# A change to a kernel

A Trainium2 kernel in raw Bass. Each change is traced through the code before it is run; then its result is given, and at the end why.

## The inputs

From the reference program:

~~~python
kernel_name = 'mk_prb_d1_jaxref_r8_18aa20'
~~~

The reference program's inputs, by name, type and shape:

~~~text
L0_attn_x: float32 [2, 1024, 256]
L0_attn_wq_down: float32 [256, 192]
L0_attn_wq_nope: float32 [192, 2048]
L0_attn_wq_rope: float32 [192, 1024]
L0_attn_wkv_down: float32 [256, 64]
L0_attn_wv_up: float32 [64, 3072]
L0_attn_wk_nope: float32 [64, 2048]
L0_attn_wk_rope: float32 [64, 1024]
L0_attn_wo: float32 [3072, 256]
L0_ffn_gate_w: float32 [32, 256]
L0_ffn_w_gate_proj: float32 [32, 96, 256]
L0_ffn_w_up_proj: float32 [32, 96, 256]
L0_ffn_w_down_proj: float32 [32, 256, 96]
~~~

## The kernel

This version passes the check below. Parts that the changes do not touch are left out, as marked.

~~~python
import numpy as np
import concourse.bass as bass
import concourse.mybir as mybir
from contextlib import ExitStack
F32 = mybir.dt.float32
F32R = mybir.dt.float32r
BF16 = mybir.dt.bfloat16
ALU = mybir.AluOpType
ACT = mybir.ActivationFunctionType
AXX = mybir.AxisListType.X
B, T, C = 2, 1024, 256
N = B * T
H, DN, DR = 16, 128, 64
D = DN + DR
QR, KVR = 192, 64
E, I, TOPK = 32, 96, 8
P = 128
NT = N // P
CH = 512
NCH = N // CH
TPC = CH // P
PAIRS = H // 2
SCALE = 1.0 / D ** 0.5
EPS = 1e-5
MASKED = -float(2 ** 120)
IT = E * I // P
PAIRSWAP = [x ^ 1 for x in range(32)]
def ge(engine, semaphore, value):
    if not isinstance(value, int) or value > 0:
        engine.wait_ge(semaphore, value)
def tensors(nc, ctx, specs):
    return [ctx.enter_context(nc.sbuf_tensor(name, shape, dt)) for name, shape, dt in specs]
def fold_nope(nc, raw_a, out):
    qn = raw_a[:, 0:512].rearrange("p (e n) -> p e n", e=2)
    kn = raw_a[:, 512:640].rearrange("p (e n) -> p e n", e=2)
    for part in range(2):
        for at, e in ((0, 1), (64, 0)):
            mm = nc.tensor.matmul(out[:, part * P + at:part * P + at + 64], qn[:, e, part * P:(part + 1) * P],
                                  kn[:, e, :], start=True, stop=True)
    return mm
def prepare(nc, d, keep):
    ctx = ExitStack()
    with ctx:
        ident = keep["ident"]
        x, xn, wl, wkg, stats, mv, var, std, rinv, tmp = tensors(nc, ctx, [
            ("x", [P, NT, C], F32), ("xn", [P, NT, C], F32),
            ("wl", [P, 2, 3 * P], F32), ("wkg", [P, 2, KVR + E], F32),
            ("stats", [P, NT, 6], F32), ("mv", [P, NT, 2], F32), ("var", [P, NT], F32), ("std", [P, NT], F32),
            ("rinv", [P, NT], F32), ("rtmp", [P, NT], F32)])
        xT, = tensors(nc, ctx, [("xT", [P, 2, N], F32)])
        ps_t = [[ctx.enter_context(nc.psum_tensor(f"ps_t{h}{k}", [P, CH], F32)) for k in range(2)] for h in range(2)]
        ps_l = [ctx.enter_context(nc.psum_tensor(f"ps_l{k}", [P, CH], F32)) for k in range(3)]
# ... lines 53 to 58 stand in the diff
        latent_ready, natural_ready = sem("latent_ready"), sem("natural_ready")
        hi_copied, lo_done, ahead_loaded, xT_stored = sem("hi_copied"), sem("lo_done"), sem("ahead_loaded"), sem("xT_stored")
        block = ctx.enter_context(nc.Block())
        xv = d["x"].rearrange("(n p) c -> p n c", p=P)
        @block.sync
        def _(sp):
            for g in range(NCH):
                sp.dma_start(x[:, g * TPC:(g + 1) * TPC, :], xv[:, g * TPC:(g + 1) * TPC, :]).then_inc(x_loaded[g], 16)
# ... lines 67 to 73 stand in the diff
            sp.dma_start(keep["raw_b"][:, :], d["b"][0]).then_inc(ahead_loaded, 16)
            for g in range(NCH):
                sp.wait_ge(xT_ready, 2 * (g + 1))
# ... lines 77 to 80 left out
        def _(dve):
            def normalise(g):
                tiles = range(g * TPC, (g + 1) * TPC)
                q = slice(g * TPC, (g + 1) * TPC)
# ... lines 85 to 87 left out
                dve.wait_ge(stats_done, TPC * (g + 1))
                for t in tiles:
                    nc.vector.bn_aggr(mv[:, t, :], stats[:, t, :]).then_inc(aggregated, 1)
                dve.wait_ge(aggregated, TPC * (g + 1))
                nc.vector.tensor_scalar(var[:, q], mv[:, q, 1], EPS, None, ALU.add).then_inc(norm_step, 1)
# ... lines 93 to 99 left out
                nc.vector.tensor_scalar(tmp[:, q], tmp[:, q], -0.5, 1.5, ALU.mult, ALU.add).then_inc(norm_step, 1)
# ... lines 101 to 103 left out
                for t in tiles:
                    nc.vector.tensor_scalar(xn[:, t, :], x[:, t, :], mv[:, t, 0:1], rinv[:, t:t + 1],
                                            ALU.subtract, ALU.mult).then_inc(normed, 1)
            def low_parts(g):
# ... lines 108 to 110 left out
                for count, lo, ps, hi in (
# ... lines 112 to 117 left out
                    nc.vector.tensor_tensor(lo, ps, hi.bitcast(F32), ALU.subtract).then_inc(lo_done, 1)
# ... lines 119 to 138 left out
        def _(act):
            act.dma_start(ident[:, :], d["ident"]).then_inc(ident_loaded, 16)
            def root(g):
                act.wait_ge(norm_step, 6 * g + 1)
                nc.scalar.activation(std[:, g * TPC:(g + 1) * TPC], var[:, g * TPC:(g + 1) * TPC], ACT.Sqrt).then_inc(std_done, 1)
            def take_xT(g):
                act.wait_ge(transposed, 2 * TPC * (g + 1))
                for k in range(2):
                    nc.scalar.activation(xT[:, k, g * CH:(g + 1) * CH], ps_t[g % 2][k][:, :], ACT.Copy).then_inc(xT_ready, 1)
# ... lines 148 to 151 left out
            for g in range(NCH):
# ... lines 153 to 173 left out
                nat = ps_n[:, 0:TPC * (KVR + E)].rearrange("p (t n) -> p t n", t=TPC)
                nc.scalar.activation(keep["kvn"][:, g * TPC:(g + 1) * TPC, :], nat[:, :, 0:KVR], ACT.Copy).then_inc(hi_copied, 1)
                nc.scalar.activation(keep["logits"][:, g * TPC:(g + 1) * TPC, :], nat[:, :, KVR:KVR + E], ACT.Copy).then_inc(hi_copied, 1)
        @block.tensor
        def _(pe):
            pe.wait_ge(ident_loaded, 16)
            def turn(g):
                ge(pe, xT_ready, 2 * (g - 1))
                for j in range(TPC):
                    t = g * TPC + j
                    pe.wait_ge(normed, t + 1)
# ... lines 185 to 191 stand in the diff
                    turn(g + 1)
                pe.wait_ge(xT_ready, 2 * (g + 1))
                for m, lows in ((2, 3), (0, 4), (1, 5)):
                    ge(pe, lo_done, 5 * (g - 1) + lows if g else 0)
                    ge(pe, hi_copied, 7 * (g - 1) + lows if g else 0)
# ... lines 197 to 202 stand in the diff
                        mm = nc.tensor.matmul(ps_n[:, j * (KVR + E):(j + 1) * (KVR + E)], xT[:, k, (g * TPC + j) * P:(g * TPC + j + 1) * P],
                                              wkg[:, k, :], start=k == 0, stop=k == 1)
                mm.then_inc(natural_ready, 1)
                if g == 1:
# ... lines 207 to 209 left out
                    fold_nope(nc, keep["raw_a"], ps_t[0][0]).then_inc(folded, 1)
ROUND = 1024
UNITS = ROUND // CH
SLOTS = 3
UP_AT, DOWN_AT, TW = C, 2 * C, 3 * C
TURN_EXPERTS = SLOTS * P // I
assert TURN_EXPERTS * I == SLOTS * P and IT % SLOTS == 0
def load_routing(sp, d, to, slot, turn, loaded):
    for expert in range(slot * P // I, (slot * P + P - 1) // I + 1):
        first, end = max(0, expert * I - slot * P), min(P, (expert + 1) * I - slot * P)
        source = d["wT"][bass.ds(turn * TURN_EXPERTS + expert, 1), :].broadcast_to([end - first, ROUND])
# ... lines 221 to 227 stand in the diff
    for b in range(B):
        for name in STAGE:
            if (name in ("B", "WA") and b) or (first and b == 0 and name in ("Lp", "Yp0", "Yp1")):
                continue
            if last and (name == "WA" or (b and name in PROLOGUE)):
# ... lines 233 to 235 left out
FIRST, LATER, LAST = misc_order(first=True), misc_order(), misc_order(last=True)
AFTER_FIRST = len(PROLOGUE) + len(FIRST)
# ... lines 238 to 253 left out
def misc_predecessor(i, b, name):
    if b is None:
        at = PROLOGUE.index(name) - 2
        return (0, None, PROLOGUE[at]) if at >= 0 else None
    if isinstance(i, int) and i == 0:
        at = FIRST.index((b, name)) - 2
        return (0, *FIRST[at]) if at >= 0 else (0, None, PROLOGUE[at])
    at = (LAST if isinstance(i, int) and i == PAIRS - 1 else LATER).index((b, name)) - 2
# ... lines 262 to 276 left out
def pieces():
    got = [(e, t, 0, (t + 1) * P) for e in range(2) for t in range(TPC)]
    for t in range(TPC, 2 * TPC):
        for e in range(2):
            got += [(e, t, 0, CH), (e, t, CH, (t + 1) * P - CH)]
    return got
PIECES = pieces()
NP = len(PIECES)
# ... lines 285 to 290 stand in the diff
U = 2 * STEPS
TURNS = {1: (0, 1), 4: (2, 3)}
def is_first(i):
    return isinstance(i, int) and i == 0
def is_last(i, b=None):
    return isinstance(i, int) and i == PAIRS - 1 and b in (None, B - 1)
def attend(nc, d, keep):
    ctx = ExitStack()
    with ctx:
        khi, klo, kvn = keep["khi"], keep["klo"], keep["kvn"]
        qhi, qlo = ([[ctx.enter_context(nc.sbuf_tensor(f"q{w}{b}{e}", [P, T], F32R)) for e in range(2)] for b in range(B)]
# ... lines 302 to 304 left out
        rest, shifted, top, total = tensors(nc, ctx, [
            ("rest", [P, NT, E], F32), ("shifted", [P, NT, E], F32), ("top", [P, NT, 8], F32), ("total", [P, NT], F32)])
        logits, w2 = keep["logits"], keep["w2"]
# ... lines 308 to 316 left out
        bank = lambda name: ctx.enter_context(nc.psum_tensor(name, [P, CH], F32))
# ... lines 318 to 321 left out
        sem = lambda name: ctx.enter_context(nc.semaphore(name))
        a_loaded, b_loaded = sem("a_loaded"), sem("b_loaded")
        route_step, route_exp = sem("route_step"), sem("route_exp")
        scores_ready, exp_done, pv_done = sem("scores_ready"), sem("exp_done"), sem("pv_done")
        misc_ready = sem("misc_ready")
        piece_ready, piece_max, halves_joined = sem("piece_ready"), sem("piece_max"), sem("halves_joined")
        shift0_done, shift1_done = sem("shift0_done"), sem("shift1_done")
        a_split, b_split = keep["a_split"], sem("b_split")
        w_transposed, w_rows, w_stored = sem("w_transposed"), sem("w_rows"), sem("w_stored")
        rope_in, rope_sin, rope_sum = sem("rope_in"), sem("rope_sin"), sem("rope_sum")
        hi_done, latent_lo, rope_lo = sem("hi_done"), sem("latent_lo"), sem("rope_lo")
        sum_pool, sum_dve = sem("sum_pool"), sem("sum_dve")
        o_copied, rec_done, on_done, ohi_done, olo_done, y_added = (sem("o_copied"), sem("rec_done"), sem("on_done"),
# ... lines 335 to 388 left out
        def _(pe):
# ... lines 390 to 398 left out
            def fold_b(i, b):
# ... lines 400 to 402 left out
                def products(out):
                    for e in range(2):
                        for h in range(2):
                            mm = nc.tensor.matmul(out[64 * e:64 * e + 64, 0:C], vt[:, e, h, :], wo[:, e, h, :], start=h == 0, stop=h == 1)
                    return mm
                side(i, b, "B", products)
            def project(i, b, name, p, to_b):
# ... lines 410 to 418 left out
                def products(out):
                    for n, (w, x) in enumerate(passes):
                        mm = nc.tensor.matmul(out[:, :], w, x, start=n == 0, stop=n == len(passes) - 1)
                    return mm
                side(i, b, name, products)
            def piece(s, n, b):
                e, t, k0, keys = PIECES[n]
                ge(pe, piece_max, s * NP + n - 1)
                if n == 0:
                    pe.wait_ge(hi_done, s * 12 + 8)
                if n == 8:
                    pe.wait_ge(hi_done, s * 12 + 12)
                out = ps_m[n % 2]
                diagonal = k0 + keys == (t + 1) * P
                mm = nc.tensor.matmul(out[:, 0:keys], qhi[b][e][:, t * P:(t + 1) * P], khi[b][e][:, k0:k0 + keys],
                                      start=True, stop=not diagonal)
                if diagonal:
                    mm = nc.tensor.matmul(out[:, keys - P:keys], mask16[:, :], ident16[:, :], start=False, stop=True)
                mm.then_inc(piece_ready, 1)
# ... lines 438 to 444 stand in the diff
                if k == 0:
                    pe.wait_ge(shift0_done, s * 8 + 8)
                if k == TPC:
                    pe.wait_ge(shift1_done, s * 8 + 8)
                ge(pe, exp_done, u - 2)
# ... lines 450 to 467 left out
            def turn_weights(chunks):
                pe.wait_ge(route_step, 2 * NT + 6)
                pe.wait_ge(piece_max, B * PAIRS * NP)
                for g in chunks:
                    ge(pe, w_rows, g - 1)
                    for j in range(TPC):
                        mm = nc.tensor.transpose(ps_m[g % 2][0:E, j * P:(j + 1) * P], w2[:, g * TPC + j, :], ident[:, :])
                    mm.then_inc(w_transposed, 1)
            def row_sums(i, b, name, s, c):
                for e in range(2):
                    pe.wait_ge(*sums(s, c, 7 if c else 3, e))
                def products(out):
                    for e in range(2):
                        mm = nc.tensor.matmul(out[64 * e:64 * e + 64, :], ones[:, 0:64], first[:, c, e, :], start=True, stop=True)
# ... lines 482 to 492 left out
            def body(i):
                for b in range(B):
                    s = i * 2 + b
                    earlier = b == 1 or not is_first(i)
                    p = i + 1 if b else i
                    for k in range(STEPS):
                        def side_work(half):
                            for name in SIDE.get((k, half), ()):
# ... lines 501 to 505 left out
                                elif name == "Lp":
                                    if earlier:
                                        row_sums(i, b, name, s - 1, 1)
                                elif name == "L0":
                                    row_sums(i, b, name, s, 0)
                                elif name[:2] == "Yp":
                                    if earlier:
                                        project_out(i, b, name, s - 1, 1, int(name[2]))
                                elif name[0] == "Y":
                                    project_out(i, b, name, s, 0, int(name[1]))
# ... lines 516 to 521 stand in the diff
                        maxima(0)
                        side_work(0)
                        scores(s, b, k, 1)
                        maxima(1)
                        if k:
                            values(s, b, k - 1)
                        elif earlier:
                            values(s - 1, 1 - b, STEPS - 1)
                        maxima(2)
                        side_work(1)
                        maxima(3)
                        if is_last(i, b) and k in TURNS:
# ... lines 534 to 540 stand in the diff
            values(s, 1, STEPS - 1)
            n = BEFORE_LAST + len(LAST)
            for e in range(2):
                pe.wait_ge(*sums(s, 1, 7, e))
            pe.wait_ge(y_added, s * 4 + 2)
            for e in range(2):
                mm = nc.tensor.matmul(ps_x[n % 2][64 * e:64 * e + 64, :], ones[:, 0:64], first[:, 1, e, :], start=True, stop=True)
            mm.then_inc(misc_ready, 1)
# ... lines 549 to 555 left out
        def _(act):
# ... lines 557 to 571 left out
            def first_free(i, b, c):
                if c == 0:
                    if b == 1:
                        act.wait_ge(misc_ready, misc(i, 0, "L0")[0] + 1)
                    elif not is_first(i):
                        act.wait_ge(misc_ready, misc(i, 0, "QR0")[0] - 2)
                elif b == 1 or not is_first(i):
                    act.wait_ge(misc_ready, misc(i, b, "Lp")[0] + 1)
            def latent_hi(i, b, c, to_b):
# ... lines 581 to 583 left out
                nc.scalar.activation(qhi[to_b][1][0:64, cs], ps_x[x][0:64, :], ACT.Copy).then_inc(hi_done, 1)
                nc.scalar.activation(qhi[to_b][0][64:P, cs], ps_x[x][64:P, :], ACT.Copy).then_inc(hi_done, 1)
            def rope_hi(s, c, to_b):
                cs = slice(c * CH, (c + 1) * CH)
                for g, to in ((2 * c, qhi), (2 * c + 1, khi)):
                    act.wait_ge(rope_sum, s * 4 + g + 1)
                    nc.scalar.activation(to[to_b][0][0:64, cs], t1[0:64, g, :], ACT.Copy).then_inc(hi_done, 1)
                    nc.scalar.activation(to[to_b][1][64:P, cs], t1[64:P, g, :], ACT.Copy).then_inc(hi_done, 1)
            def shift_matrix(s, c):
                if c == 0:
                    act.wait_ge(piece_max, s * NP + 8)
# ... lines 595 to 612 left out
            def body(i):
                for b in range(B):
                    s = i * 2 + b
                    earlier = b == 1 or not is_first(i)
                    for k in range(STEPS):
                        if k in (0, TPC):
                            first_free(i, b, k // TPC)
                        exponent(s, k, 0)
                        if k == 3 and not is_last(i, b):
                            latent_hi(i, b, 0, 1 - b)
# ... lines 623 to 629 stand in the diff
                                latent_hi(i, b, 1, 1 - b)
                                rope_hi(s + 1, 0, 1 - b)
                            if earlier:
                                last = misc(i, 0, "Y1")[0] if b else misc(i, 0, "QR0")[0] - 1
# ... lines 634 to 636 left out
                        if k == 5 and not is_last(i, b):
                            rope_hi(s + 1, 1, 1 - b)
                        if k == 7:
                            out_hi(s, 0, misc(i, b, "Yp1")[0] if earlier else None)
                        if k == 8 and not is_last(i, b):
                            shift_matrix(s + 1, 0)
                        if is_last(i, b) and k - 1 in TURNS:
                            for g in TURNS[k - 1]:
                                act.wait_ge(rope_lo, 8 * B * PAIRS)
                                act.wait_ge(w_transposed, g + 1)
                                nc.scalar.activation(wst[:, g * CH:(g + 1) * CH], ps_m[g % 2][0:E, :], ACT.Copy).then_inc(w_rows, 1)
                        if is_last(i, b) and k in (6, 7):
                            act.wait_ge(keep["xT_loaded"], 16)
                            nc.scalar.activation(keep["xhi"][k - 6][:, 0:ROUND], keep["xtf"][:, k - 6, :], ACT.Copy).then_inc(keep["x_hi"], 1)
# ... lines 651 to 663 stand in the diff
            copy_out(s, 1)
            out_hi(s, 1, BEFORE_LAST + len(LAST) - 1)
        @block.vector
        def _(dve):
            def rope_products(i, b, name, g, s):
                n, x = misc(i, b, name)
                c = g // 2
                ge(dve, rope_lo, (s - 1) * 8 + 2 * g + 2)
# ... lines 672 to 674 left out
            def latent_low(i, b, c, s, to_b):
                _, x = misc(i, b, f"QL{c}")
                cs = slice(c * CH, (c + 1) * CH)
                dve.wait_ge(hi_done, s * 12 + 2 * c + 2)
                nc.vector.tensor_tensor(qlo[to_b][1][0:64, cs], ps_x[x][0:64, :], qhi[to_b][1][0:64, cs].bitcast(F32),
                                        ALU.subtract).then_inc(latent_lo, 1)
                nc.vector.tensor_tensor(qlo[to_b][0][64:P, cs], ps_x[x][64:P, :], qhi[to_b][0][64:P, cs].bitcast(F32),
                                        ALU.subtract).then_inc(latent_lo, 1)
            def split_a(i, b, p):
# ... lines 684 to 689 left out
                nc.vector.tensor_tensor(rlo[:, :], raw_a[:, 640:1024], rhi[:, :].bitcast(F32), ALU.subtract).then_inc(a_split, 1)
                nc.vector.tensor_tensor(llo[:, :], ps_x[x][:, 0:256], lhi[:, :].bitcast(F32), ALU.subtract).then_inc(a_split, 1)
            def split_b(i, b):
# ... lines 693 to 696 left out
                nc.vector.tensor_tensor(blo[:, :], ps_x[x][:, 0:256], bhi[:, :].bitcast(F32), ALU.subtract).then_inc(b_split, 1)
            def join_halves(s):
                dve.wait_ge(piece_max, s * NP + NP)
                ge(dve, shift1_done, s * 8)
                nc.vector.tensor_tensor(nm1c[:, :], nm1[:, 0, :], nm1[:, 1, :], ALU.min).then_inc(halves_joined, 1)
            def maximum(s, n):
                e, t, k0, keys = PIECES[n]
                dve.wait_ge(piece_ready, s * NP + n + 1)
                if n == 0:
                    ge(dve, shift0_done, s * 8)
                if n == 8:
                    ge(dve, halves_joined, s)
                col = e * TPC + t % TPC
                to = nm0[:, col:col + 1] if t < TPC else nm1[:, int(k0 > 0), col:col + 1]
                nc.vector.tensor_reduce(out=to, in_=ps_m[n % 2][:, 0:keys], axis=AXX, op=ALU.max, negate=True).then_inc(piece_max, 1)
            def add_probs(s, k):
# ... lines 713 to 718 left out
                nc.vector.tensor_tensor(first[:, c, 0, off:], first[:, c, 0, off:], probs(k, 0), ALU.add).then_inc(sum_dve, 1)
            def normalise(n, x, s, c):
# ... lines 721 to 725 left out
                ge(dve, olo_done, s * 2 + c)
                nc.vector.tensor_tensor(on[:, :], oe[:, :], rec[:, :], ALU.mult).then_inc(on_done, 1)
            def add_out(n, x, s, b, c, m):
                dve.wait_ge(misc_ready, n + 1)
                ge(dve, y_added, s * 4 + 2 * c + m - 4)
                at = slice(b * T + c * CH, b * T + (c + 1) * CH)
                nc.vector.tensor_tensor(yacc[:, m, at], yacc[:, m, at], ps_x[x][:, :], ALU.add).then_inc(y_added, 1)
            def rope(i, b, c, s):
                for g, name in ((2 * c, f"QR{c}"), (2 * c + 1, f"KR{c}")):
                    rope_products(i, b, name, g, s)
            def body(i):
                for b in range(B):
# ... lines 738 to 744 stand in the diff
                        if k == 2 and earlier:
                            normalise(*misc(i, b, "Lp"), s - 1, 1)
                        if k in (3, 4) and not is_last(i, b):
# ... lines 748 to 756 stand in the diff
                                if k in (5, 6) and earlier:
                                    add_out(*misc(i, b, f"Yp{k - 5}"), s - 1, 1 - b, 1, k - 5)
                                if k == 7 and b == 0 and not is_last(i):
# ... lines 760 to 777 stand in the diff
                dve.wait_ge(route_step, 2 * NT + 2)
                dve.wait_ge(route_exp, 1)
                nc.vector.tensor_tensor(rest[:, :, :], rest[:, :, :], shifted[:, :, :], ALU.mult).then_inc(route_step, 1)
                dve.wait_ge(route_step, 2 * NT + 3)
                nc.vector.tensor_reduce(out=total[:, :], in_=rest[:, :, :], axis=AXX, op=ALU.add).then_inc(route_step, 1)
                dve.wait_ge(route_step, 2 * NT + 4)
                nc.vector.reciprocal(total[:, :], total[:, :]).then_inc(route_step, 1)
                dve.wait_ge(route_step, 2 * NT + 5)
                nc.vector.tensor_tensor(w2[:, :, :], rest[:, :, :], total[:, :].rearrange("p (n o) -> p n o", o=1).broadcast_to([P, NT, E]),
# ... lines 787 to 795 stand in the diff
            n = BEFORE_LAST + len(LAST)
            normalise(n, n % 2, s, 1)
            for m in range(2):
                add_out(n + 1 + m, (n + 1 + m) % 2, s, 1, 1, m)
        @block.gpsimd
        def _(pool):
            def rope_sum_of(s, g):
                c = g // 2
                pool.wait_ge(rope_in, s * 8 + 2 * g + 2)
                nc.gpsimd.tensor_tensor(sh[:, g, :], sh[:, g, :], sinv[:, c * CH:(c + 1) * CH], ALU.mult).then_inc(rope_sin, 1)
                pool.wait_ge(rope_sin, s * 4 + g + 1)
                nc.gpsimd.tensor_tensor(t1[:, g, :], t1[:, g, :], sh[:, g, :], ALU.add).then_inc(rope_sum, 1)
            def rope_low(s, g, to_b, before):
                c = g // 2
                cs = slice(c * CH, (c + 1) * CH)
                hi, lo = (khi, klo) if g % 2 else (qhi, qlo)
                pool.wait_ge(*before)
                pool.wait_ge(rope_sum, s * 4 + g + 1)
                pool.wait_ge(hi_done, s * 12 + 4 + 2 * (g + 1))
                for e, rows in ((0, slice(0, 64)), (1, slice(64, P))):
                    ge(pool, rope_lo, s * 8 + 2 * g + e)
                    nc.gpsimd.tensor_tensor(lo[to_b][e][rows, cs], t1[rows, g, :], hi[to_b][e][rows, cs].bitcast(F32),
                                            ALU.subtract).then_inc(rope_lo, 1)
                pool.wait_ge(rope_lo, s * 8 + 2 * g + 2)
            def add_probs(s, k):
# ... lines 821 to 826 left out
                nc.gpsimd.tensor_tensor(first[:, c, 1, off:], first[:, c, 1, off:], probs(k, 1), ALU.add).then_inc(sum_pool, 1)
            def out_low(s, c):
                pool.wait_ge(ohi_done, s * 2 + c + 1)
                nc.gpsimd.tensor_tensor(olo[:, :], on[:, :], ohi[:, :].bitcast(F32), ALU.subtract).then_inc(olo_done, 1)
            def body(i):
                for b in range(B):
                    s = i * 2 + b
                    earlier = b == 1 or not is_first(i)
# ... lines 835 to 843 left out
                    for k in range(TPC + 1, STEPS):
# ... lines 845 to 848 left out
                        else:
                            before = sums(s, 1, k - TPC, 1)
                        if is_last(i, b) and k in (8, 9):
                            pool.wait_ge(keep["x_hi"], k - 7)
                            nc.gpsimd.tensor_tensor(keep["xlo"][k - 8][:, 0:ROUND], keep["xtf"][:, k - 8, :],
                                                    keep["xhi"][k - 8][:, 0:ROUND].bitcast(F32), ALU.subtract).then_inc(keep["x_lo"], 1)
                        if is_last(i, b) and k == 10:
                            pool.wait_ge(keep["expert_hi"], 1)
                            nc.gpsimd.tensor_tensor(keep["wlo"][0], keep["raw"][0], keep["whi"][0].bitcast(F32),
# ... lines 858 to 867 stand in the diff
    ctx = ExitStack()
    with ctx:
        yacc, w2, ident = keep["yacc"], keep["w2"], keep["ident"]
        xtf, xhi, xlo = (keep[name] for name in ("xtf", "xhi", "xlo"))
        raw, whi, wlo, routing = (list(keep[name]) for name in ("raw", "whi", "wlo", "routing"))
        for held, name, width, dt in ((raw, "raw", TW, F32), (whi, "whi", TW, F32R), (wlo, "wlo", TW, F32R),
                                      (routing, "routing", ROUND, F32)):
            for q in range(len(held), SLOTS):
                held.append(ctx.enter_context(nc.sbuf_tensor(f"{name}{q}", [P, width], dt))[:, :])
        xres, yout = tensors(nc, ctx, [
            ("xres", [P, NT, C], F32), ("yout", [P, NT, C], F32)])
        gs, hf, hh, hl = tensors(nc, ctx, [
# ... lines 880 to 886 stand in the diff
        x_hi, x_lo, expert_hi, expert_lo = (keep[n] for n in ("x_hi", "x_lo", "expert_hi", "expert_lo"))
        gate_ready, up_ready, silu_done, gated, h_done, h_hi, h_lo, down_done = (
            sem("gate_ready"), sem("up_ready"), sem("silu_done"), sem("gated"), sem("h_done"),
            sem("h_hi"), sem("h_lo"), sem("down_done"))
        y_summed, y_transposed, y_final, stored = sem("y_summed"), sem("y_transposed"), sem("y_final"), sem("stored")
        block = ctx.enter_context(nc.Block())
        UR = IT * UNITS
        ROUNDS = N // ROUND
        TR = ROUND // P
# ... lines 896 to 902 left out
        def _(sp):
# ... lines 904 to 907 left out
            for r in range(ROUNDS):
                def body(i):
                    for q in range(SLOTS):
                        sp.wait_ge(expert_lo, i * SLOTS + (r * IT + q + 1))
                        sp.dma_start(raw[q], d["e"][i * SLOTS + (q + SLOTS)]).then_inc(w_loaded[q], 16)
                        if not isinstance(i, int) or r or q:
                            before = (q - 1) % SLOTS
                            sp.wait_ge(gated, i * (SLOTS * UNITS) + (r * UR + q * UNITS))
                            load_routing(sp, d, routing[before], before, i + (r * (IT // SLOTS) + (q > 0)), routing_loaded[before])
                    if isinstance(i, int) and r + 1 < ROUNDS:
                        sp.wait_ge(x_lo, 2 * (r + 1))
                        sp.dma_start(xtf[:, :, :], d["xT"][:, :, (r + 1) * ROUND:(r + 2) * ROUND]).then_inc(x_loaded, 16)
                        sp.dma_start(xres[:, :, :], xv).then_inc(res_loaded, 16)
                    if isinstance(i, int) and r:
                        sp.wait_ge(y_final, r * TR)
                        sp.dma_start(ov[:, (r - 1) * TR:r * TR, :], yout[:, (r - 1) * TR:r * TR, :]).then_inc(stored, 16)
                tiles_loop(sp, body)
            at = (ROUNDS - 1) * TR
            for half in range(2):
                tiles = slice(at + half * (TR // 2), at + (half + 1) * (TR // 2))
                sp.wait_ge(y_final, tiles.stop)
                sp.dma_start(ov[:, tiles, :], yout[:, tiles, :]).then_inc(stored, 16)
            sp.wait_ge(stored, 16 * (ROUNDS + 1))
            for q in range(SLOTS):
                sp.wait_ge(w_loaded[q], 16 * (1 + ROUNDS * (IT // SLOTS)))
                sp.wait_ge(routing_loaded[q], ROUTED * ((q < SLOTS - 1) + ROUNDS * (IT // SLOTS)))
        @block.tensor
        def _(pe):
# ... lines 936 to 955 stand in the diff
                pe.wait_ge(x_lo, 2 * r + 2)
                def body(i):
                    for q in range(SLOTS):
                        for c in range(UNITS):
                            n = i * (SLOTS * UNITS) + (r * UR + q * UNITS + c)
                            tokens = slice((r * UNITS + c) * CH, (r * UNITS + c + 1) * CH)
                            if c == 0:
                                pe.wait_ge(expert_lo, i * SLOTS + (r * IT + q + 1))
                            ge(pe, silu_done, n)
                            for out_ps, w0, done in ((ps_g, 0, gate_ready), (ps_u, UP_AT, up_ready)):
                                if done is up_ready:
                                    ge(pe, h_done, n)
                                for k in range(2):
# ... lines 969 to 971 left out
                                    mm = nc.tensor.matmul(out_ps[:, :], wlo[q][:, cols], xhi[k][:, tokens], start=False, stop=k == 1)
                                mm.then_inc(done, 1)
                            if c:
                                down(r, i, q, c - 1, isinstance(i, int) and q == 0)
                            elif q:
# ... lines 977 to 987 stand in the diff
                act.wait_ge(x_loaded, 16 * (r + 1))
                for k in range(2):
                    nc.scalar.activation(xhi[k][:, r * ROUND:(r + 1) * ROUND], xtf[:, k, :], ACT.Copy).then_inc(x_hi, 1)
            def split_weights(turn, q, n):
                act.wait_ge(w_loaded[q], turn * 16 + 16)
                ge(act, down_done, n * UNITS - UNITS * (SLOTS - 1))
                nc.scalar.activation(whi[q], raw[q], ACT.Copy).then_inc(expert_hi, 1)
            for r in range(ROUNDS):
                def body(i):
                    for q in range(SLOTS):
                        for c in range(UNITS):
# ... lines 999 to 1001 left out
                            nc.scalar.activation(gs[:, c, :], ps_g[:, :], ACT.Silu).then_inc(silu_done, 1)
# ... lines 1003 to 1006 left out
                    if isinstance(i, int) and r + 1 < ROUNDS:
# ... lines 1008 to 1010 left out
        def _(dve):
            def split_x(r):
                for k in range(2):
                    dve.wait_ge(x_hi, 2 * r + k + 1)
                    at = slice(r * ROUND, (r + 1) * ROUND)
                    nc.vector.tensor_tensor(xlo[k][:, at], xtf[:, k, :], xhi[k][:, at].bitcast(F32), ALU.subtract).then_inc(x_lo, 1)
# ... lines 1017 to 1029 stand in the diff
                        for c in range(UNITS):
                            n = i * (SLOTS * UNITS) + (r * UR + q * UNITS + c)
                            dve.wait_ge(silu_done, n + 1)
                            dve.wait_ge(routing_loaded[q], i * ROUTED + (r * (IT // SLOTS) + 1) * ROUTED)
# ... lines 1034 to 1036 left out
                            ge(dve, h_lo, n - 1)
                            nc.vector.tensor_tensor(hf[:, c, :], gs[:, c, :], ps_u[:, :], ALU.mult).then_inc(h_done, 1)
                            if c == 0:
                                split_weights((q + 1) % SLOTS, i * SLOTS + (r * IT + q + 1))
# ... lines 1041 to 1054 stand in the diff
                def body(i):
                    for q in range(SLOTS):
                        for c in range(UNITS):
                            n = i * (SLOTS * UNITS) + (r * UR + q * UNITS + c)
                            pool.wait_ge(h_hi, n + 1)
                            ge(pool, down_done, n - 1)
                            nc.gpsimd.tensor_tensor(hl[:, c, :], hf[:, c, :], hh[:, c, :].bitcast(F32), ALU.subtract).then_inc(h_lo, 1)
                tiles_loop(pool, body)
def build(nc, d, out):
    ctx = ExitStack()
    with ctx:
# ... lines 1066 to 1078 left out
        keep["routing_loaded"] = [ctx.enter_context(nc.semaphore(f"routing_loaded{q}")) for q in range(SLOTS)]
        keep["w_loaded"] = [ctx.enter_context(nc.semaphore(f"w_loaded{q}")) for q in range(SLOTS)]
# ... lines 1081 to 1093 left out
def laid_out(inputs):
# ... lines 1095 to 1097 left out
    wkg = np.concatenate([wkvd, g["L0_ffn_gate_w"].T], axis=1)
# ... lines 1099 to 1135 left out
def kernel(**inputs):
# ... lines 1137 to 1141 left out
    d["xT"] = nc.dram_tensor("xT_scratch", [P, 2, N], F32, kind="Internal").ap()
# ... lines 1143 to 1147 left out
~~~

## The check

Each version is built for the chip and then run in the instruction-level simulator with its race detector on. The run must end, and the outputs must be finite and agree with the reference within bounds. A version can fail by a data race, a semaphore race, a deadlock, NaN or inf, wrong values, a read of memory that it has not written, or a refusal by the build. The simulator fills memory that was never written with NaN and refuses most reads of bytes that still belong to an earlier tile.

## Change 1, to the kernel above

~~~diff
--- before.py
+++ after.py
@@ -53,6 +53,7 @@
         ps_n = ctx.enter_context(nc.psum_tensor("ps_n", [P, CH], F32))
         sem = lambda name: ctx.enter_context(nc.semaphore(name))
         x_loaded = [sem(f"x_loaded{g}") for g in range(NCH)]
+        wkg_loaded = sem("wkg_loaded")
         y_zeroed, ident_loaded, consts16_done, folded = sem("y_zeroed"), sem("ident_loaded"), sem("consts16_done"), sem("folded")
         weights_loaded, stats_done, aggregated, norm_step = sem("weights_loaded"), sem("stats_done"), sem("aggregated"), sem("norm_step")
         std_done, normed, transposed, xT_ready = sem("std_done"), sem("normed"), sem("transposed"), sem("xT_ready")
@@ -67,7 +68,7 @@
                 if g == 0:
                     sp.dma_start(wl[:, :, :], d["wl"]).then_inc(weights_loaded, 16)
                 if g == 1:
-                    sp.dma_start(wkg[:, :, :], d["wkg"]).then_inc(weights_loaded, 16)
+                    sp.dma_start(wkg[:, :, :], d["wkg"]).then_inc(wkg_loaded, 16)
             for name, to in (("cos", keep["cosv"]), ("sin", keep["sinv"]), ("ones", keep["ones"]), ("mask", keep["raw_mask"])):
                 sp.dma_start(to[:, :], d[name]).then_inc(ahead_loaded, 16)
             sp.dma_start(keep["raw_a"][:, :], d["a"][0]).then_inc(ahead_loaded, 16)
@@ -185,7 +186,7 @@
                     for k in range(2):
                         nc.tensor.transpose(ps_t[g % 2][k][:, j * P:(j + 1) * P], xn[:, t, k * P:(k + 1) * P], ident[:, :]).then_inc(transposed, 1)
             turn(0)
-            pe.wait_ge(weights_loaded, 32)
+            pe.wait_ge(weights_loaded, 16)
             for g in range(NCH):
                 s = slice(g * CH, (g + 1) * CH)
                 if g + 1 < NCH - 1:
@@ -197,6 +198,7 @@
                     for k in range(2):
                         mm = nc.tensor.matmul(ps_l[m][:, :], wl[:, k, m * P:(m + 1) * P], xT[:, k, s], start=k == 0, stop=k == 1)
                     mm.then_inc(latent_ready, 1)
+                pe.wait_ge(wkg_loaded, 16)
                 ge(pe, hi_copied, 7 * g)
                 for j in range(TPC):
                     for k in range(2):
@@ -221,7 +223,7 @@
         sp.dma_start(to[first:end, :], source).then_inc(loaded, 16)
 ROUTED = 16 * 2
 STEPS = 12
-PROLOGUE = ["QR0", "KR0", "QR1", "KR1", "QL0", "QL1"]
+PROLOGUE = ["QR0", "KR0", "QL0", "QR1", "KR1", "QL1"]
 STAGE = ["QR0", "KR0", "QR1", "KR1", "Lp", "QL0", "QL1", "L0", "Yp0", "Yp1", "B", "WA", "Y0", "Y1"]
 def misc_order(first=False, last=False):
     got = []
@@ -285,6 +287,10 @@
 PIECE_AT = dict(zip([(5, 2), (5, 3)] + [(k, n) for k in (6, 7, 8, 9) for n in range(4)] + [(k, n) for k in (10, 11) for n in range(3)],
                     range(NP)))
 assert len(PIECE_AT) == NP
+OWN_AT = [(1, n) for n in (0, 1, 3, 3)] + [(k, n) for k in (2, 3) for n in (0, 0, 1, 2, 2, 3)]
+def own_pieces(k, slot):
+    return [2 * TPC + n for n, at in enumerate(OWN_AT) if at == (k, slot)]
+assert len(OWN_AT) == NP - 2 * TPC
 SIDE = {(0, 0): ["QR0"], (0, 1): ["KR0"], (1, 0): ["QR1"], (1, 1): ["KR1"], (2, 0): ["Lp"], (2, 1): ["QL0"], (3, 1): ["QL1"],
         (4, 1): ["L0"], (5, 1): ["Yp0"], (6, 1): ["Yp1"], (7, 0): ["B"], (7, 1): ["WA"], (10, 0): ["Y0"], (10, 1): ["Y1"]}
 assert [x for at in sorted(SIDE) for x in SIDE[at]] == STAGE
@@ -438,7 +444,12 @@
             def scores(s, b, k, e):
                 c, j, off, diagonal = step_of(k)
                 u = s * U + 2 * k + e
-                if k == 0 and e == 0:
+                started = not isinstance(s, int) or s > 0
+                if k == 0 and e == 0 and not started:
+                    pe.wait_ge(hi_done, 8)
+                    pe.wait_ge(latent_lo, 2)
+                    pe.wait_ge(rope_lo, 4)
+                if k == (0 if started else TPC) and e == 0:
                     pe.wait_ge(hi_done, s * 12 + 12)
                     pe.wait_ge(latent_lo, s * 4 + 4)
                     pe.wait_ge(rope_lo, s * 8 + 8)
@@ -516,6 +527,9 @@
                                 else:
                                     project(i, b, name, p, 1 - b)
                         def maxima(slot):
+                            if is_first(i) and b == 0:
+                                for n in own_pieces(k, slot):
+                                    piece(0, n, 0)
                             if (k, slot) in PIECE_AT and not is_last(i, b):
                                 piece(s + 1, PIECE_AT[k, slot], 1 - b)
                         scores(s, b, k, 0)
@@ -534,7 +548,7 @@
                             turn_weights(TURNS[k])
             for name in PROLOGUE:
                 project(0, None, name, 0, 0)
-            for n in range(NP):
+            for n in range(2 * TPC):
                 piece(0, n, 0)
             pairs_loop(pe, body)
             s = 2 * PAIRS - 1
@@ -623,7 +637,9 @@
                         exponent(s, k, 1)
                         if k == 0 and earlier:
                             copy_out(s - 1, 1)
-                        if k == 1:
+                        if k == 0 and b == 0 and is_first(i):
+                            rope_hi(0, 1, 0)
+                        if k == (1 if earlier else 3):
                             shift_matrix(s, 1)
                         if k == 3:
                             if not is_last(i, b):
@@ -651,13 +667,12 @@
                         if is_last(i, b) and k == 8:
                             act.wait_ge(keep["w_loaded"][0], 16)
                             nc.scalar.activation(keep["whi"][0], keep["raw"][0], ACT.Copy).then_inc(keep["expert_hi"], 1)
-                        if k == 6 and b == 0 and not earlier:
+                        if k == 9 and b == 0 and not earlier:
                             act.wait_ge(route_step, NT + 1)
                             nc.scalar.activation(shifted[:, :, :], shifted[:, :, :], ACT.Exp).then_inc(route_exp, 1)
             for c in range(2):
                 latent_hi(0, None, c, 0)
-            for c in range(2):
-                rope_hi(0, c, 0)
+            rope_hi(0, 0, 0)
             shift_matrix(0, 0)
             pairs_loop(act, body)
             s = 2 * PAIRS - 1
@@ -738,7 +753,7 @@
                     s = i * 2 + b
                     earlier = b == 1 or not is_first(i)
                     for k in range(STEPS):
-                        if k == 0:
+                        if k == 0 and earlier:
                             join_halves(s)
                         if k < 2 and not is_last(i, b):
                             rope(i, b, k, s + 1)
@@ -748,9 +763,12 @@
                             latent_low(i, b, k - 3, s + 1, 1 - b)
                         if k == 7 and b == 0:
                             split_b(i, b)
-                        if k == 4 and is_first(i):
-                            route_weights() if b else route_choice()
+                        if k == 4 and b and is_first(i):
+                            route_weights()
                         for slot in range(4):
+                            if not earlier:
+                                for n in own_pieces(k, slot):
+                                    maximum(0, n)
                             if (k, slot) in PIECE_AT and not is_last(i, b):
                                 maximum(s + 1, PIECE_AT[k, slot])
                             if slot == 2:
@@ -760,18 +778,25 @@
                                     split_a(i, b, i + 1)
                             if k == 10 and slot in (0, 2):
                                 add_out(*misc(i, b, f"Y{slot // 2}"), s, b, 0, slot // 2)
+                        if k == 3 and not earlier:
+                            join_halves(s)
                         if k % TPC or k > TPC:
                             add_probs(s, k)
                         if k == 4:
                             normalise(*misc(i, b, "L0"), s, 0)
-            def route_choice():
-                for t in range(NT):
-                    nc.vector.max(top[:, t, :], logits[:, t, :]).then_inc(route_step, 1)
-                dve.wait_ge(route_step, NT)
-                nc.vector.tensor_tensor(shifted[:, :, :], logits[:, :, :], top[:, :, 0:1].broadcast_to([P, NT, E]),
-                                        ALU.subtract).then_inc(route_step, 1)
-                for t in range(NT):
-                    nc.vector.match_replace(rest[:, t, :], top[:, t, :], logits[:, t, :], MASKED * 64).then_inc(route_step, 1)
+                        if k in (6, 7, 8) and b == 0 and is_first(i):
+                            route_choice(k - 6)
+            def route_choice(part):
+                if part == 0:
+                    for t in range(NT):
+                        nc.vector.max(top[:, t, :], logits[:, t, :]).then_inc(route_step, 1)
+                elif part == 1:
+                    dve.wait_ge(route_step, NT)
+                    nc.vector.tensor_tensor(shifted[:, :, :], logits[:, :, :], top[:, :, 0:1].broadcast_to([P, NT, E]),
+                                            ALU.subtract).then_inc(route_step, 1)
+                else:
+                    for t in range(NT):
+                        nc.vector.match_replace(rest[:, t, :], top[:, t, :], logits[:, t, :], MASKED * 64).then_inc(route_step, 1)
             def route_weights():
                 dve.wait_ge(route_step, 2 * NT + 1)
                 nc.vector.tensor_tensor(rest[:, :, :], rest[:, :, :], logits[:, :, :], ALU.not_equal).then_inc(route_step, 1)
@@ -787,9 +812,8 @@
                                         ALU.mult).then_inc(route_step, 1)
             for c in range(2):
                 rope(0, None, c, 0)
-            for c in range(2):
                 latent_low(0, None, c, 0, 0)
-            for n in range(NP):
+            for n in range(2 * TPC):
                 maximum(0, n)
             pairs_loop(dve, body)
             s = 2 * PAIRS - 1
@@ -858,10 +882,11 @@
                                                     ALU.subtract).then_inc(keep["expert_lo"], 1)
                         if k in (5, 6, 8, 9) and not is_last(i, b):
                             rope_low(s + 1, k - 5 if k < 7 else k - 6, 1 - b, before)
-            for g in range(4):
-                rope_sum_of(0, g)
-            for g in range(4):
-                rope_low(0, g, 0, (rope_sum, 4))
+            for c in range(2):
+                for g in (2 * c, 2 * c + 1):
+                    rope_sum_of(0, g)
+                for g in (2 * c, 2 * c + 1):
+                    rope_low(0, g, 0, (rope_sum, 2 * c + 2))
             pairs_loop(pool, body)
             out_low(2 * PAIRS - 1, 1)
 def mix(nc, d, keep, out):
@@ -880,7 +905,7 @@
             ("gs", [P, 2, CH], F32), ("hf", [P, 2, CH], F32), ("hh", [P, 2, CH], F32R), ("hl", [P, 2, CH], F32R)])
         bank = lambda name: ctx.enter_context(nc.psum_tensor(name, [P, CH], F32))
         ps_y = [[bank(f"ps_y{m}{c}") for c in range(UNITS)] for m in range(2)]
-        ps_g, ps_u, ps_t = bank("ps_g"), bank("ps_u"), bank("ps_tr")
+        ps_g, ps_u, ps_t = bank("ps_g"), bank("ps_u"), [bank(f"ps_tr{k}") for k in range(2)]
         sem = lambda name: ctx.enter_context(nc.semaphore(name))
         x_loaded, res_loaded, w_loaded = keep["xT_loaded"], sem("res_loaded"), keep["w_loaded"]
         routing_loaded = keep["routing_loaded"]
@@ -936,20 +961,19 @@
             def down(r, i, q, c, first):
                 pe.wait_ge(h_lo, i * (SLOTS * UNITS) + (r * UR + q * UNITS + c + 1))
                 if first:
-                    ge(pe, y_summed, r * 4)
+                    ge(pe, y_summed, (r - 1) * 4 + 2 * c + 2 if r else 0)
                 for m in range(2):
                     cols = slice(DOWN_AT + m * P, DOWN_AT + (m + 1) * P)
                     nc.tensor.matmul(ps_y[m][c][:, :], whi[q][:, cols], hh[:, c, :], start=first, stop=False, skip_group_check=True)
                     nc.tensor.matmul(ps_y[m][c][:, :], whi[q][:, cols], hl[:, c, :], start=False, stop=False, skip_group_check=True)
                     mm = nc.tensor.matmul(ps_y[m][c][:, :], wlo[q][:, cols], hh[:, c, :], start=False, stop=True, skip_group_check=True)
                 mm.then_inc(down_done, 1)
-            def turn_back(r):
-                for t in range(TR):
-                    if t % 2 == 0:
-                        pe.wait_ge(y_summed, r * 4 + 2 * (t // TPC) + 2)
-                        ge(pe, y_final, r * TR + t)
+            def turn_back(r, c):
+                pe.wait_ge(y_summed, r * 4 + 2 * c + 2)
+                for t in range(c * TPC, (c + 1) * TPC):
+                    ge(pe, y_final, r * TR + t - t % 2 - 2)
                     for m in range(2):
-                        mm = nc.tensor.transpose(ps_t[:, (t % 2) * C + m * P:(t % 2) * C + (m + 1) * P],
+                        mm = nc.tensor.transpose(ps_t[t // 2 % 2][:, (t % 2) * C + m * P:(t % 2) * C + (m + 1) * P],
                                                  yacc[:, m, r * ROUND + t * P:r * ROUND + (t + 1) * P], ident[:, :])
                     mm.then_inc(y_transposed, 1)
             for r in range(ROUNDS):
@@ -977,11 +1001,15 @@
                                 down(r, i, q - 1, UNITS - 1, isinstance(i, int) and q == 1)
                             elif not isinstance(i, int):
                                 down(r, i - 1, SLOTS - 1, UNITS - 1, False)
+                            elif r:
+                                down(r - 1, IT // SLOTS - 1, SLOTS - 1, UNITS - 1, False)
                     if isinstance(i, int) and r:
-                        turn_back(r - 1)
+                        for c in range(UNITS):
+                            turn_back(r - 1, c)
                 tiles_loop(pe, body)
-                down(r, IT // SLOTS - 1, SLOTS - 1, UNITS - 1, False)
-            turn_back(ROUNDS - 1)
+            turn_back(ROUNDS - 1, 0)
+            down(ROUNDS - 1, IT // SLOTS - 1, SLOTS - 1, UNITS - 1, False)
+            turn_back(ROUNDS - 1, 1)
         @block.scalar
         def _(act):
             def split_x(r):
@@ -1017,13 +1045,13 @@
             def split_weights(q, n):
                 dve.wait_ge(expert_hi, n + 1)
                 nc.vector.tensor_tensor(wlo[q], raw[q], whi[q].bitcast(F32), ALU.subtract).then_inc(expert_lo, 1)
-            def add_residual(r):
+            def add_residual(r, c):
                 dve.wait_ge(res_loaded, 16)
-                for t in range(0, TR, 2):
+                for t in range(c * TPC, (c + 1) * TPC, 2):
                     dve.wait_ge(y_transposed, r * TR + t + 2)
                     for h in range(2):
                         n = r * TR + t + h
-                        nc.vector.tensor_tensor(yout[:, n, :], xres[:, n, :], ps_t[:, h * C:(h + 1) * C], ALU.add).then_inc(y_final, 1)
+                        nc.vector.tensor_tensor(yout[:, n, :], xres[:, n, :], ps_t[t // 2 % 2][:, h * C:(h + 1) * C], ALU.add).then_inc(y_final, 1)
             for r in range(ROUNDS):
                 def body(i):
                     for q in range(SLOTS):
@@ -1041,14 +1069,16 @@
                     if isinstance(i, int) and r + 1 < ROUNDS:
                         split_x(r + 1)
                     if isinstance(i, int) and r:
-                        add_residual(r - 1)
+                        for c in range(UNITS):
+                            add_residual(r - 1, c)
                 tiles_loop(dve, body)
                 for c in range(UNITS):
                     dve.wait_ge(down_done, (r + 1) * UR - (UNITS - 1 - c))
                     for m in range(2):
                         at = slice(r * ROUND + c * CH, r * ROUND + (c + 1) * CH)
                         nc.vector.tensor_tensor(yacc[:, m, at], yacc[:, m, at], ps_y[m][c][:, :], ALU.add).then_inc(y_summed, 1)
-            add_residual(ROUNDS - 1)
+                    if r == ROUNDS - 1:
+                        add_residual(r, c)
         @block.gpsimd
         def _(pool):
             for r in range(ROUNDS):
~~~

### Trace

1. Hunks in order.
- Prepare: a new semaphore `wkg_loaded`; the wkg DMA increments it, and PE waits `weights_loaded` 16 and later `wkg_loaded` 16.
- `PROLOGUE` is reordered, touching the ps_x banks and `misc_predecessor`.
- `OWN_AT`/`own_pieces` are added. `scores` gets split waits, and the PE prologue issues pieces 0..7 only, with 8..23 in the body (ps_m).
- ACT: `rope_hi(0,1,0)` moves to k=0, `shift_matrix(0,1)` to k=3, the routing Exp to k=9.
- DVE: `join_halves(0)` moves to k=3, own maxima are added, `route_choice` is split over k=6,7,8, and the prologue is interleaved.
- Pool: the prologue is grouped by c.
- Mix: `ps_t` becomes two banks, the last `down` of a round is deferred, `turn_back` and `add_residual` go by c, and the `first` wait changes.

2. Prepare. Does every reader of wkg wait on it? The printed reader is the ps_n matmul, and `pe.wait_ge(wkg_loaded, 16)` stands above it for each g. The wl matmuls wait `weights_loaded` 16, whose only remaining printed increment is the wl DMA. Sixteen means all data landed, as the Trainium skill's DMA page says, and splitting two in-flight DMAs over two semaphores is the safe form. PE queue order gives SP nothing to wait for.

3. Prologue banks. The indices are QR0 0, KR0 1, QL0 2, QR1 3, KR1 4, QL1 5, with bank n%2. The predecessors are QL0←QR0, QR1←KR0, KR1←QL0, QL1←QR1. DVE consumes QR0, KR0, QL0, QR1, KR1, QL1, the same order as PE. `latent_low` c=0 waits `hi_done` 2 from ACT's first `latent_hi`. ACT's second `latent_hi` needs QL1, which needs QR1 read by DVE; DVE has passed QL0 by then. No cycle. FIRST entries 0 and 1 now follow PROLOGUE[-2]=KR1 (bank 0) and QL1 (bank 1); numbers 6 and 7 are banks 0 and 1, so they match. The release counts are left out; the visible part goes by name.

4. `hi_done` values. ACT: latent c0 →2, latent c1 →4, `rope_hi(0,0)` →8, then `rope_hi(0,1)` in the body →12. `latent_hi` for s=1 starts at k=3, after 12. Pool's `rope_low` waits 6, 8, 10, 12 for g=0..3. The meaning of each count is unchanged.

5. Does Pool block ACT? Pool runs sums g0,g1, lows g0,g1 (hi_done 8, ACT prologue), sums g2,g3 (`rope_in` 6 and 8, DVE prologue), then low g2, which waits `hi_done` 10. ACT's `rope_hi(0,1)` at k=0 waits `rope_sum` 3 and 4, already produced before Pool's low g2. ACT reaches it after both exponents of k=0, whose scores need `hi_done` 8, `latent_lo` 2, `rope_lo` 4 and `shift0_done` 8. All of these come from the prologues: `shift_matrix(0,0)` waits `piece_max` 8, and pieces 0..7 need `hi_done` 8. Progress holds.

6. Are the weaker waits enough at k=0..3? Those steps have c=0, with queries and keys in columns 0:512. `rope_hi` and `rope_low` of c=1 write 512:1024 only. `latent_lo` 2 covers both rows of c=0, and `rope_lo` 4 covers g=0 and 1. At k=4, `k == (0 if started else TPC)` brings 12, 4, 8. For s=1 or a symbolic s, `started` is true and k=0 takes the full waits.

7. Piece schedule. NP = 8+16 = 24, and OWN_AT has 4+12 = 16. At k=1, PE issues score e0, piece 8 (hi_done 12, ACT k=0), QR1, score e1, piece 9 (needs piece_max 8, present), values(0), KR1, then 10 and 11. DVE at k=1 first does rope QR1 and KR1. Would PE stop at piece 10 before KR1? No: piece 10 sits in slot 3, after `side_work(1)`. DVE's rope for s=1 also waits `rope_lo` 6 and 8, met by Pool once `rope_hi(0,1)` ran. Then DVE takes 8..11.

8. k=2: pieces 12,13 | 14 | 15,16 | 17, each waiting `piece_max` n-1, and DVE follows in the same order. At k=3 DVE first waits `hi_done` 14 in `latent_low` c0; ACT gives it after exponent(3,0), whose score PE issues before piece 18. QL0 was issued at k=2. DVE then does 18..23 and `join_halves(0)` with `piece_max` 24. ACT's `shift_matrix(0,1)` follows exponent(3,1), whose score is between pieces 19 and 20; it needs the joined halves, and DVE by then no longer waits for ACT on its maxima. PE at k=4 waits `shift1_done` 8. DVE's k=4 `latent_low` c1 waits `hi_done` 16, given by ACT after that shift. Next-head pieces begin at (5,2), so piece 24+0 waits `piece_max` 23. The chain closes without a cycle. The body of `shift_matrix` is left out.

9. Buffers of the maxima: n=8's `ge(dve, halves_joined, s)` is 0 for s=0 and 1 for s=1, met at k=3. `join_halves` runs for s=1 at k=0 because `earlier` is true. nm1 for s=1 is written only after the first join.

10. Routing. Part 0 gives `route_step` 16, part 1 waits 16 and gives 17, part 2 gives 33. ACT at k=9 waits NT+1 = 17, issued by DVE at the end of k=7. DVE through k=7 needs nothing ACT does at k=9. `match_replace` reads top after DVE has already waited for 16. `route_weights` comes at b=1, k=4, with waits 2·NT+1 onward, after `route_exp`. The calls sit inside the k loop and the names are bound before `pairs_loop`.

11. Mix PSUM: 4 ps_y, ps_g, ps_u, 2 ps_tr make 8 banks of 2 KiB, all 16 KiB. The printed lines hold no other bank in mix, and prepare itself uses 4+3+1 = 8, so none is held in `keep`. It fits.

12. Deferred `down`, r=1, UR=48, IT=24. PE at q=0,c=0 waits `x_lo` 4 (made during round 0), `expert_lo` 25 (DVE splits it at round 0's last q, c=0), `silu_done` 48 and `h_done` 48. Does any of these depend on `down_done` 48? DVE's `down_done` 48 wait stands after all of them. ACT's split for n=24 needs `down_done` 44. Then `down` waits `h_lo` 7·6+0+6 = 48 and brings `down_done` to 48. Overwriters of hh[:,1] are unit 49; its write lines are left out, but the numbering is unchanged. whi[2] is rewritten after a count covering the deferred product.

13. ps_y reuse. For r=1, first at c=0 waits `y_summed` 2 and at c=1 waits 4; DVE reads bank c=0 at counts 1,2 and c=1 at 3,4. The deferred product on c=1 comes before its `start=True` at q=1. While DVE reads ps_y[m][0] at `down_done` 47, of the ps_y banks PE writes only ps_y[m][1]. Different banks do not collide, per the Trainium skill's PSUM page.

14. ps_tr reuse. t=0,1 bank 0, t=2,3 bank 1, t=4 waits `y_final` 2, t=6 waits 4; in round 1 the waits are 6, 8, 10, 12. Each equals the last DVE read of that bank. DVE reads after `y_transposed` t+2, so both transposed tiles are complete.

15. Tail. `turn_back(1,0)` waits `y_summed` 6; DVE gives it after `down_done` 95, already counted. DVE then adds residuals 0..3 (`y_final` to 12) and waits 96. PE issues the last `down`, then `turn_back(1,1)` with `y_summed` 8 and `y_final` 10 and 12. The store waits 12 and 16.

16. Weighing: no fault is found in the printed lines. The riskiest new access is the k=0..3 score on half-ready q and k, closed by the `hi_done` 8, `latent_lo` 2, `rope_lo` 4 waits with disjoint columns. The tightest ordering is piece 10 behind KR1, closed by the empty slot 2 at k=1. What remains uncertain is the unseen release counts. The forecast is a pass.

Verdict before the run: it passes the check (chance of passing: 86 in 100).

### Result

The version passed the check.

## Why change 1 passed

A near version deadlocked:

~~~text
DeadlockException: Deadlock detected!
simulate(): machine quiescent with 25 timeline(s) still parked — deadlock:
  core 0 I-2869: parked on SemWait { wait: SyncWait { sync_type: semaphore, id: 139, ant_name: Some("scores_ready"), wait_mode: sem_ge_imm, wait_value: Some(5), wait_reg: None }, receive_overhead_ns: 8 }
  core 0 I-3976: parked on SemWait { wait: SyncWait { sync_type: semaphore, id: 142, ant_name: Some("misc_ready"), wait_mode: sem_ge_imm, wait_value: Some(10), wait_reg: None }, receive_overhead_ns: 7 }
[cut]
~~~

From that version to this one:

~~~diff
--- before.py
+++ after.py
@@ -288,5 +288,5 @@
                     range(NP)))
 assert len(PIECE_AT) == NP
-OWN_AT = [(1, n) for n in range(4)] + [(k, n) for k in (2, 3) for n in (0, 0, 1, 2, 2, 3)]
+OWN_AT = [(1, n) for n in (0, 1, 3, 3)] + [(k, n) for k in (2, 3) for n in (0, 0, 1, 2, 2, 3)]
 def own_pieces(k, slot):
     return [2 * TPC + n for n, at in enumerate(OWN_AT) if at == (k, slot)]
~~~

The place closest to breaking is the first head's k=1, where PE and DVE wait on each other. DVE runs `rope(i, b, k, s + 1)` before any maximum of that step, so `piece_max` stays at 8 until QR1 and KR1 are ready. PE issues KR1 in `side_work(1)`, between `maxima(2)` and `maxima(3)`. Piece n waits `ge(pe, piece_max, s * NP + n - 1)`: piece 8 needs 7, piece 9 needs 8, piece 10 needs 9.

In this version `OWN_AT` begins `(1, n) for n in (0, 1, 3, 3)`. Pieces 8 and 9 precede KR1 and need at most 8; pieces 10 and 11 follow KR1.

The near version's `range(4)` put piece 10 in slot 2, ahead of KR1. PE then waits for `piece_max` 9, while DVE waits for KR1. With six prologue entries, KR1 is entry 9, so its wait is `misc_ready` 10, the value in I-3976. The `scores_ready` 5 of I-2869 is likely ACT at k=2, e=0, whose score PE never reaches. The cut message does not print PE's own wait, so that part is likely.

The deciding rule comes from the code: an in-order queue must not wait for a count whose producer first needs something later on that queue.

The trace in hindsight. The forecast was right. Step 7 decided it: it asked whether PE would stop at piece 10 before KR1 and answered with "piece 10 sits in slot 3, after `side_work(1)`"; step 16 names this the tightest ordering. Recounting gives the same values for the piece slots, `hi_done` 14 and 16, `route_step` 16, 17 and 33, `h_lo` 48, and the `y_final` waits. The bodies of `shift_matrix` and the release counts, left out in steps 3 and 8, and the write lines for `hh` in step 12, were unseen; the pass settles them for the simulator only, and no run on a chip is shown.

To carry over. When work that waits on another engine's count is moved into a schedule slot, compare that count with what the other engine can reach before it needs an item still later on the waiting queue.
